# A change to a kernel

A Trainium2 kernel in raw Bass. Each change is traced through the code before it is run; then its result is given, and at the end why.

## The inputs

From the reference program:

~~~python
kernel_name = 'mk_perceiver_d4_seqx_r4_9edc8f'
~~~

The reference program's inputs, by name, type and shape:

~~~text
x: float32 [64, 32, 256]
ctx_1024: float32 [64, 257, 256]
fside_1x1xSxS2_0: float32 [1, 1, 32, 257]
mask_BxS2_ik0: int32 [64, 257]
mask_Bx1x1xS2_bf1: bool [64, 1, 1, 257]
L0_xattn_Wq_c: float32 [256, 256]
L0_xattn_bq_c: float32 [256]
L0_xattn_Wk_s: float32 [256, 256]
L0_xattn_bk_s: float32 [256]
L0_xattn_Wv_s: float32 [256, 256]
L0_xattn_bv_s: float32 [256]
L0_xattn_Wq_s: float32 [256, 256]
L0_xattn_bq_s: float32 [256]
L0_xattn_Wk_c: float32 [256, 256]
L0_xattn_bk_c: float32 [256]
L0_xattn_Wv_c: float32 [256, 256]
L0_xattn_bv_c: float32 [256]
L0_xattn_Wg: float32 [256, 512]
L0_xattn_bg: float32 [256]
L0_attn_w_q: float32 [256, 256]
L0_attn_w_k: float32 [256, 256]
L0_attn_w_v: float32 [256, 256]
L0_attn_w_o: float32 [256, 256]
L0_attn_b_o: float32 [256]
L0_ffn_ln_scale: float32 [256]
L0_ffn_ln_bias: float32 [256]
L0_ffn_attn_w: float32 [256, 256]
L0_ffn_attn_b: float32 [256]
L0_ffn_gate_w: float32 [8, 256]
L0_ffn_w1: float32 [8, 256, 1024]
L0_ffn_b1: float32 [8, 1024]
L0_ffn_w2: float32 [8, 1024, 256]
L0_ffn_b2: float32 [8, 256]
L0_ffn_next_w: float32 [256, 256]
L0_ffn_next_b: float32 [256]
L1_xattn_Wq: float32 [256, 256]
L1_xattn_bq: float32 [256]
L1_xattn_Wk: float32 [256, 256]
L1_xattn_bk: float32 [256]
L1_xattn_Wv: float32 [256, 256]
L1_xattn_bv: float32 [256]
L1_xattn_Wo: float32 [256, 256]
L1_xattn_bo: float32 [256]
L1_attn_Wq: float32 [512, 256]
L1_attn_bq: float32 [512]
L1_attn_Wk: float32 [512, 256]
L1_attn_bk: float32 [512]
L1_attn_Wv: float32 [512, 256]
L1_attn_bv: float32 [512]
L1_attn_Wo: float32 [256, 512]
L1_attn_bo: float32 [256]
L1_ffn_gamma: float32 [256]
L1_ffn_beta: float32 [256]
L1_ffn_w_q: float32 [2048, 256]
L1_ffn_keys: float32 [8, 64, 2, 128]
L1_ffn_key_in: float32 [4096, 256]
L1_ffn_key_out: float32 [4096, 256]
L2_xattn_Wq: float32 [256, 256]
L2_xattn_bq: float32 [256]
L2_xattn_Wk: float32 [256, 256]
L2_xattn_bk: float32 [256]
L2_xattn_Wv: float32 [256, 256]
L2_xattn_bv: float32 [256]
L2_xattn_Wo: float32 [256, 256]
L2_xattn_bo: float32 [256]
L2_attn_q_w: float32 [256, 256]
L2_attn_q_b: float32 [256]
L2_attn_k_w: float32 [256, 256]
L2_attn_k_b: float32 [256]
L2_attn_v_w: float32 [256, 256]
L2_attn_v_b: float32 [256]
L2_attn_o_w: float32 [256, 256]
L2_attn_o_b: float32 [256]
L2_ffn_router_w: float32 [8, 256]
L2_ffn_experts_bias: float32 [8]
L2_ffn_w1: float32 [8, 256, 512]
L2_ffn_w3: float32 [8, 256, 512]
L2_ffn_w2: float32 [8, 512, 256]
L2_ffn_sw1: float32 [1, 256, 512]
L2_ffn_sw3: float32 [1, 256, 512]
L2_ffn_sw2: float32 [1, 512, 256]
L3_xattn_Wq: float32 [256, 16, 16]
L3_xattn_Wk: float32 [256, 16, 16]
L3_xattn_Wv: float32 [256, 16, 16]
L3_xattn_Wo: float32 [16, 16, 256]
L3_attn_W_kqv: float32 [256, 768]
L3_attn_b_kqv: float32 [768]
L3_attn_W_proj: float32 [256, 256]
L3_attn_b_proj: float32 [256]
L3_attn_slopes: float32 [16]
L3_ffn_router_w: float32 [8, 256]
L3_ffn_router_bias: float32 [8]
L3_ffn_sw1: float32 [256, 512]
L3_ffn_sw3: float32 [256, 512]
L3_ffn_sw2: float32 [512, 256]
L3_ffn_ew1: float32 [8, 256, 256]
L3_ffn_ew2: float32 [8, 256, 256]
~~~

## The kernel

This version passes the check below. Parts that the changes do not touch are left out, as marked.

~~~python
from contextlib import ExitStack
import numpy as np
import concourse.bass as bass
from concourse import mybir
from concourse.alu_op_type import AluOpType as ALU
ACT = mybir.ActivationFunctionType
F32 = mybir.dt.float32
BF16 = mybir.dt.bfloat16
I32 = mybir.dt.int32
U8 = mybir.dt.uint8
U32 = mybir.dt.uint32
X = mybir.AxisListType.X
# ... lines 13 to 16 left out
S = 32
KEYS = 257
T = B * S
NT = T // P
# ... lines 21 to 62 left out
    where, at = {}, 0
# ... lines 64 to 68 left out
class Core:
    def __init__(self, nc, inputs, x_sb, const, where, packs):
# ... lines 71 to 74 left out
        self.rows_flat = nc.dram_tensor("rows_by_expert", (REGION_BLOCKS * P, ROW), F32, kind="Internal").ap()
        self.rows_by_expert = self.rows_flat.rearrange("(b p) d -> b p d", p=P)
        self.y_by_choice = nc.dram_tensor("y_by_choice", (DUMP + ROUTED_BLOCKS * P, D), F32, kind="Internal").ap()
        self.rows_cleared = nc.alloc_semaphore("rows_cleared")
    def table(self, name, rows=P):
        at, n = self.where[name]
# ... lines 81 to 107 left out
    engine.nop(nofuse=True)
# ... lines 109 to 113 left out
def after(engine, sem, count, alone=False):
# ... lines 115 to 120 left out
def staged_tiles(engine, turn, count=NT, first=1):
# ... lines 122 to 141 left out
def self_attention(core, tag, rope=False, alibi=False):
# ... lines 143 to 147 left out
    with ExitStack() as ctx:
        def sb(name, shape, dt=F32):
            return ctx.enter_context(nc.sbuf_tensor(f"{tag}_{name}", shape, dt))
        def ps(name, shape):
            return ctx.enter_context(nc.psum_tensor(f"{tag}_{name}", shape, F32))
# ... lines 153 to 234 left out
        def _(pe):
# ... lines 236 to 250 left out
            def turn_rows(i):
                if there(i, -1):
                    pe.wait_ge(s["ctx_normed"], i)
                    after(pe, s["xnT_ready"], i + XA if there(i, XA - 1) else NT)
                if there(i, XA):
                    pe.wait_ge(s["xn_ready"], i + XA + 1)
                    after(pe, s["xnT_ready"], i + XA)
                    after(pe, s["ctxT_ready"], i - 1)
                    for c in range(C):
                        last = nc.tensor.transpose(ps_t[:, 0, c, :], xn[:, c * P:c * P + P], ident)
                if there(i, -1):
                    after(pe, s["ctxT_ready"], i - 1)
                    rows = mixed[:].rearrange("p r g d -> p (r g d)")
                    for c in range(C):
                        last = nc.tensor.transpose(ps_t[:, 1, c, :], rows[:, c * P:c * P + P], ident)
                last.then_inc(s["turned"], 1)
# ... lines 267 to 318 left out
            def turn(i, par):
# ... lines 320 to 325 left out
                if there(i, -1) or there(i, XA):
                    turn_rows(i)
# ... lines 328 to 486 left out
def cross_attention(core, tag, mask=None, mask_type=None):
# ... lines 488 to 490 left out
    with ExitStack() as ctx:
        def sb(name, shape, dt=F32):
            return ctx.enter_context(nc.sbuf_tensor(f"{tag}_{name}", shape, dt))
        def ps(name, shape):
            return ctx.enter_context(nc.psum_tensor(f"{tag}_{name}", shape, F32))
# ... lines 496 to 978 left out
def complex_attention(core, tag):
# ... lines 980 to 984 left out
    with ExitStack() as ctx:
        def sb(name, shape, dt=F32):
            return ctx.enter_context(nc.sbuf_tensor(f"{tag}_{name}", shape, dt))
        def ps(name, shape):
            return ctx.enter_context(nc.psum_tensor(f"{tag}_{name}", shape, F32))
# ... lines 990 to 1240 left out
def gated_cross_attention(core, tag):
# ... lines 1242 to 1244 left out
    with ExitStack() as ctx:
        def sb(name, shape, dt=F32):
            return ctx.enter_context(nc.sbuf_tensor(f"{tag}_{name}", shape, dt))
        def ps(name):
            return ctx.enter_context(nc.psum_tensor(f"{tag}_{name}", [P, 512], F32))
# ... lines 1250 to 1676 left out
def fixed_experts_ffn(core, tag):
# ... lines 1678 to 1680 left out
    U = NT // E
    N = U * P
    w = "L0_ffn_"
    with ExitStack() as ctx:
        def sb(name, shape, dt=F32):
            return ctx.enter_context(nc.sbuf_tensor(f"{tag}_{name}", shape, dt))
        def ps(name, shape):
            return ctx.enter_context(nc.psum_tensor(f"{tag}_{name}", shape, F32))
# ... lines 1689 to 1703 left out
        flatT, xn2T, xaT = sb("flatT", [P, C, N]), sb("xn2T", [P, C, N]), sb("xaT", [P, C, N])
        hT = sb("hT", [P, HC, N])
        eoT = sb("eoT", [P, C, N])
        y = sb("y", [P, U, D])
        ps_t, ps_a = ps("ps_t", [P, 4, P]), ps("ps_a", [P, C, N])
        ps_h = ps("ps_h", [P, HC // 2, 2, N])
        ps_e, ps_y = ps("ps_e", [P, C, N]), ps("ps_y", [P, U, D])
# ... lines 1711 to 1907 left out
def normed_features(core, tag, xnT_all, router=None, prefetch=None):
    nc = core.nc
    E = 8
    with ExitStack() as ctx:
        def sb(name, shape, dt=F32):
            return ctx.enter_context(nc.sbuf_tensor(f"{tag}_{name}", shape, dt))
        def ps(name, shape):
            return ctx.enter_context(nc.psum_tensor(f"{tag}_{name}", shape, F32))
        s = semaphores(nc, tag, """stats_ready mean_ready var_ready rstd_ready xn_ready weights_loaded
            xn_turned xnT_ready bank_read logits_ready logits_kept""")
# ... lines 1918 to 1920 left out
        if router:
            weights, bias_row, kind, gates = router
# ... lines 1923 to 1951 left out
        def _(pe):
# ... lines 1953 to 1960 left out
            def router_logits(slot, i):
                if router:
                    after(pe, s["logits_kept"], i - 1)
# ... lines 1964 to 1970 left out
        def _(act):
# ... lines 1972 to 1977 left out
            def keep_logits(slot, i):
                if router:
                    act.wait_ge(s["logits_ready"], i + 1)
                    nc.scalar.copy(logits[:, i, :], ps_r[:, slot]).then_inc(s["logits_kept"], 1)
            tiles_led(act, keep_xnT, keep_logits)
            if router and kind == "sigmoid":
                act.wait_ge(s["logits_kept"], NT)
                nc.scalar.activation(e[:], logits[:], ACT.Exp, scale=-1.0).then_inc(then["exp_ready"], 1)
            if router and kind == "softmax":
# ... lines 1987 to 1989 left out
        def _(dve):
# ... lines 1991 to 2008 left out
            dve.wait_ge(s["logits_kept"], NT)
            chosen = logits
            if kind == "sigmoid":
# ... lines 2012 to 2025 left out
                last = nc.vector.tensor_tensor(one_hot[:, k], place_f[:, :, k].unsqueeze(2).broadcast_to([P, NT, E]),
                                               core.table("iota")[:, 0:E].unsqueeze(1).broadcast_to([P, NT, E]),
                                               ALU.is_equal)
            step(last, "hot")
            if kind == "softmax":
                step(nc.vector.memset(weigh[:, :, 0], 1.0), "ones")
                step(nc.vector.tensor_tensor(weigh[:, :, 1], top[:, :, 1], top[:, :, 0], ALU.subtract), "gap")
                dve.wait_ge(then["exps"], 1)
            else:
                for k in range(2):
                    step(nc.vector.tensor_tensor(gates[:, :, 0:E], one_hot[:, k], sig[:], ALU.mult),
                         f"picked_{k + 1}")
                    step(nc.vector.tensor_reduce(weigh[:, :, k], gates[:, :, 0:E], X, ALU.add), f"weigh_{k + 1}")
            step(nc.vector.tensor_tensor(total[:], weigh[:, :, 0], weigh[:, :, 1], ALU.add), "total")
            if kind == "sigmoid":
                step(nc.vector.tensor_scalar(enough[:], total[:], 1e-9, None, ALU.is_gt), "enough")
                step(nc.vector.tensor_scalar(total[:], total[:], 1e-9, None, ALU.add), "total_plus")
            step(nc.vector.reciprocal(total[:], total[:]), "inverse")
            step(nc.vector.tensor_tensor(share[:], weigh[:], total[:].unsqueeze(2).broadcast_to([P, NT, 2]),
                                         ALU.mult), "share")
            if kind == "sigmoid":
                step(nc.vector.tensor_scalar(share[:], share[:], 0.5, None, ALU.subtract), "shifted")
                step(nc.vector.tensor_tensor(share[:], share[:], enough[:].unsqueeze(2).broadcast_to([P, NT, 2]),
                                             ALU.mult), "masked")
                step(nc.vector.tensor_scalar(share[:], share[:], 0.5, None, ALU.add), "shared")
            for k in range(2):
                last = nc.vector.tensor_tensor(one_hot[:, k], one_hot[:, k],
                                               share[:, :, k].unsqueeze(2).broadcast_to([P, NT, E]), ALU.mult)
            step(last, "weighed")
            nc.vector.tensor_tensor(gates[:, :, 0:E], one_hot[:, 0], one_hot[:, 1], ALU.add)
            nc.vector.memset(gates[:, :, E], 1.0)
ROUTED_BLOCKS = (2 * T + 8 * (P - 1)) // P
EXPERT_BLOCKS = T // P
REGION_BLOCKS = 8 * EXPERT_BLOCKS + 8
ROW = D + 2
DUMP = 2 * T
class BlockWeights:
    def __init__(self, core, ctx, tag, count, hidden, names, swiglu):
        nc = core.nc
        self.count, self.hidden, self.swiglu, self.ups = count, hidden, swiglu, 2 if swiglu else 1
        self.loaded = nc.alloc_semaphore(f"{tag}_loaded")
        self.up = ctx.enter_context(nc.sbuf_tensor(f"{tag}_w_up", [P, count, self.ups, C, hidden], F32))
        self.down = ctx.enter_context(nc.sbuf_tensor(f"{tag}_w_down", [P, count, hidden // P, D], F32))
        self.views = [core.inputs[k].rearrange("e (c p) n -> e p c n", p=P) for k in names]
        self.all_loaded = 16 * (self.ups + 1) * count
    def load(self, sp, first):
        for e in range(self.count):
            for k in range(self.ups):
                sp.dma_start(self.up[:, e, k], self.views[k][first + e]).then_inc(self.loaded, 16)
            sp.dma_start(self.down[:, e], self.views[self.ups][first + e]).then_inc(self.loaded, 16)
def sorted_experts_ffn(core, tag, router, routed, shared, trailing, out=None):
    nc = core.nc
    E = 8
    RB = ROUTED_BLOCKS
    RING = 4
    GT = 4
    NG = NT // GT
    weights_name, bias_name, kind = router
    order = ([("shared", i) for i in range(NT - trailing)] + [("routed", b) for b in range(RB)]
             + [("shared", i) for i in range(NT - trailing, NT)])
    N = len(order)
    FIRST = NT - trailing
# ... lines 2088 to 2093 stand in the diff
        def ps(name, shape):
            return ctx.enter_context(nc.psum_tensor(f"{tag}_{name}", shape, F32))
        s = semaphores(nc, tag, """stats_ready mean_ready var_ready rstd_ready xn_ready weights_loaded
            xn_turned xnT_ready logits_ready logits_kept tokens_named first_named
            chosen_ready ranked positions_ready experts_ready blocks_ready dump_ready scattered
            turned xsT_ready gate_up_ready up_ready activated hidden_ready hidden_turned hiddenT_ready
            down_ready y_ready home_named home_ready first_added combined x_stored""")
        rows_loaded = [nc.alloc_semaphore(f"{tag}_rows_loaded{k}") for k in range(RING)]
        y_stored = [nc.alloc_semaphore(f"{tag}_y_stored{k}") for k in range(RING)]
        y_loaded = [nc.alloc_semaphore(f"{tag}_y_loaded{k}") for k in range(NG)]
        then = semaphores(nc, tag + "g", """exp_ready one_plus sigmoid_ready chosen_by top_ready place_ready
            placed hot cleared chosen counted ranks picked placed_at
            counts counts_rounded counts_whole blocks_whole blocks_counted block_ends
            block_starts offsets limits expert_past expert_sum expert_capped expert_hot picked_block block_sum
            block_at picked_limit limit_sum slot_scaled slot_row past_limit
            ones gap exps weigh_1 weigh_2 total enough total_plus inverse share shifted masked shared""")
        wr = BlockWeights(core, ctx, tag + "r", E, *routed[1:])
        ws = BlockWeights(core, ctx, tag + "s", 1, *shared[1:])
        rows_by_expert, y_by_choice = core.rows_by_expert, core.y_by_choice
        HMAX = max(wr.hidden, ws.hidden)
        stats, mean, rstd = sb("stats", [P, NT, 6]), sb("mean", [P, NT, 2]), sb("rstd", [P, NT])
        xn_all = sb("xn_all", [P, NT, ROW])
        xs = sb("xs", [P, RING, ROW])
        xsT = sb("xsT", [P, 2, C, P])
        xnT = sb("xnT", [P, KEPT, C, P])
        hidden = sb("hidden", [P, 2, HMAX])
        hiddenT = sb("hiddenT", [P, 2, HMAX // P, P])
        y = sb("y", [P, RING, D])
        if wr.swiglu:
            chosen_y = wr.up[:].rearrange("p e a c n -> p (e a c n)")[:, 0:NT * 2 * D].rearrange(
                "p (i k d) -> p i k d", i=NT, k=2)
        else:
            chosen_y = sb("chosen_y", [P, NT, 2, D])
        rw, rb = sb("rw", [P, C, E]), sb("rb", [P, E])
        logits, by, e = sb("logits", [P, NT, E]), sb("by", [P, NT, E]), sb("e", [P, NT, E])
        sig, picked = sb("sig", [P, NT, E]), sb("picked", [P, 2, GT, E])
        top, place = sb("top", [P, NT, E]), sb("place", [P, NT, E], U32)
        place_f = sb("place_f", [P, NT, 2])
        weigh, share = sb("weigh", [P, NT, 2]), sb("share", [P, NT, 2])
        one_hot = sb("one_hot", [P, 2, NT, E])
        total, enough = sb("total", [P, NT]), sb("enough", [P, NT])
        chosen_in, earlier_in = sb("chosen_in", [P, NT, E]), sb("earlier_in", [P, NT + 1, E])
        rank = sb("rank", [P, GT, E])
        position = sb("position", [P, 2, NT])
        position_u = sb("position_u", [P, 2, NT], U32)
        counts, rounded = sb("counts", [P, E]), sb("rounded", [P, E])
        counts_i, blocks_i = sb("counts_i", [P, E], I32), sb("blocks_i", [P, E], I32)
        blocks, ends, starts = sb("blocks", [P, E]), sb("ends", [P, E]), sb("starts", [P, E])
        offset, limit = sb("offset", [P, E]), sb("limit", [P, E])
        past, expert_hot = sb("past", [P, RB, E]), sb("expert_hot", [P, RB, E])
        expert_of, expert_i = sb("expert_of", [P, RB]), sb("expert_i", [P, RB], I32)
        block_at, block_i = sb("block_at", [P, RB]), sb("block_i", [P, RB], I32)
        limit_at, slot, dump = sb("limit_at", [P, RB]), sb("slot", [P, RB]), sb("dump", [P, RB])
        filled = sb("filled", [P, RB])
        home, home_u = sb("home", [P, RB]), sb("home_u", [P, RB], U32)
        ps_x, ps_g, ps_u = ps("ps_x", [P, 2, 512]), ps("ps_g", [P, 512]), ps("ps_u", [P, 512])
        ps_h, ps_d, ps_l, ps_r = ps("ps_h", [P, 512]), ps("ps_d", [P, 512]), ps("ps_l", [P, 512]), ps("ps_r", [P, 512])
        ps_logits = [ps_l, ps_d]
        COUNTS = slice(NT * E, NT * E + E)
        ident = core.table("ident")
        block = ctx.enter_context(nc.Block())
        def tiles(g):
# ... lines 2156 to 2162 left out
        turned_blocks = [n for n in range(N) if not is_kept(n)]
# ... lines 2164 to 2232 left out
        def _(pe):
# ... lines 2234 to 2239 left out
            def router_logits(i):
                after(pe, s["logits_kept"], i - 1)
                pe.wait_ge(s["xnT_ready"], i + 1)
                for c in range(C):
                    last = nc.tensor.matmul(ps_logits[i % 2][:, 0:E], normed_rowsT(i)[:, c, :], rw[:, c, :], start=(c == 0),
                                            stop=(c == C - 1))
                last.then_inc(s["logits_ready"], 1)
            def ranks(g):
                pe.wait_ge(s["chosen_ready"], g + 1)
                after(pe, then["ranks"], g)
                at = slice(g * GT * E, (g + 1) * GT * E)
                nc.tensor.matmul(ps_r[:, at], core.table("earlier"),
                                 chosen_in[:, tiles(g), :].rearrange("p t e -> p (t e)"), start=True, stop=False)
                last = nc.tensor.matmul(ps_r[:, at], core.table("ones"),
                                        earlier_in[:, tiles(g), :].rearrange("p t e -> p (t e)"), start=False, stop=True)
                if g == NG - 1:
                    last = nc.tensor.matmul(ps_r[:, COUNTS], core.table("ones"), earlier_in[:, NT, :], start=True,
                                            stop=True)
                last.then_inc(s["ranked"], 1)
            def turn_rows(n):
                if is_kept(n):
                    return
                which, i = order[n]
                m = turned_by(n)
                if which == "routed":
                    pe.wait_ge(rows_loaded[i % RING], 16 * (i // RING + 1))
                    rows = xs[:, i % RING, :]
                else:
                    rows = xn_all[:, i, :]
                if m > 1:
                    pe.wait_ge(s["xsT_ready"], m - 1)
                else:
                    pe.wait_ge(s["xnT_ready"], NT)
                for c in range(C):
                    last = nc.tensor.transpose(ps_x[:, m % 2, c * P:c * P + P], rows[:, c * P:c * P + P], ident)
                last.then_inc(s["turned"], 1)
            def expert_of_block(n):
                if not is_routed(n):
                    return slice(0, 1)
                if order[n][1] == 0:
                    pe.wait_ge(s["experts_ready"], 1)
                    pe.wait_ge(wr.loaded, wr.all_loaded)
                k = order[n][1]
                return bass.ds(pe.value_load(expert_i[0:1, k:k + 1], min_val=0, max_val=E - 1), 1)
            def up(n, at):
                w = weights_of(n)
                if n == 0:
                    pe.wait_ge(ws.loaded, ws.all_loaded)
                if is_kept(n):
                    pe.wait_ge(s["xnT_ready"], order[n][1] + 1)
                else:
                    pe.wait_ge(s["xsT_ready"], turned_by(n) + 1)
                after(pe, s["hidden_ready"], n)
                for a, dst in enumerate((ps_g, ps_u)[:w.ups]):
                    for c in range(C):
                        last = nc.tensor.matmul(dst[:, 0:w.hidden], rowsT(n)[:, c, :],
                                                w.up[:, at, a, c, :].rearrange("p e n -> p (e n)"),
                                                start=(c == 0), stop=(c == C - 1))
                    last.then_inc(s["gate_up_ready" if a == 0 else "up_ready"], 1)
            def turn_hidden(n):
                pe.wait_ge(s["hidden_ready"], n + 1)
                after(pe, s["hiddenT_ready"], n)
                for hc in range(weights_of(n).hidden // P):
                    last = nc.tensor.transpose(ps_h[:, hc * P:hc * P + P], hidden[:, n % 2, hc * P:hc * P + P], ident)
                last.then_inc(s["hidden_turned"], 1)
            def down(n, at):
                w = weights_of(n)
                HC = w.hidden // P
                pe.wait_ge(s["hiddenT_ready"], n + 1)
                after(pe, s["y_ready"], n)
                for hc in range(HC):
                    last = nc.tensor.matmul(ps_d[:, 0:D], hiddenT[:, n % 2, hc, :],
# ... lines 2312 to 2340 stand in the diff
        @block.scalar
        def _(act):
            def keep_xnT(i):
                act.wait_ge(s["xn_turned"], i + 1)
                after(act, s["logits_ready"], i - 1)
                nc.scalar.copy(normed_rowsT(i).rearrange("p c n -> p (c n)"), ps_x[:, i % 2, 0:D]).then_inc(
                    s["xnT_ready"], 1)
            def keep_logits(i):
                act.wait_ge(s["logits_ready"], i + 1)
                nc.scalar.copy(logits[:, i, :], ps_logits[i % 2][:, 0:E]).then_inc(s["logits_kept"], 1)
                if kind == "sigmoid" and i % GT == GT - 1:
                    act.wait_ge(s["logits_kept"], i + 1)
                    nc.scalar.activation(e[:, tiles(i // GT)], logits[:, tiles(i // GT)], ACT.Exp, scale=-1.0).then_inc(
                        then["exp_ready"], 1)
            def keep_rowsT(n):
                if is_kept(n):
                    return
                m = turned_by(n)
                act.wait_ge(s["turned"], m + 1)
                if m > 1:
                    read = turned_blocks[m - 2] + 1
                    act.wait_ge(s["gate_up_ready"], read)
                    act.wait_ge(s["up_ready"], swiglu_blocks(read))
                else:
                    act.wait_ge(s["logits_ready"], NT)
                nc.scalar.copy(xsT[:, m % 2].rearrange("p c n -> p (c n)"), ps_x[:, m % 2, 0:D]).then_inc(
                    s["xsT_ready"], 1)
            def activate(n):
                w = weights_of(n)
                act.wait_ge(s["gate_up_ready"], n + 1)
                after(act, s["hidden_turned"], n - 1)
                rows = hidden[:, n % 2, 0:w.hidden]
                if w.swiglu:
                    nc.scalar.activation(rows, ps_g[:, 0:w.hidden], ACT.Silu).then_inc(s["activated"], 1)
                else:
                    nc.scalar.activation(rows, ps_g[:, 0:w.hidden], ACT.Gelu).then_inc(s["hidden_ready"], 1)
            for i in range(NT):
# ... lines 2378 to 2390 stand in the diff
        def _(dve):
            def step(ins, name, n=1):
                ins.then_inc(then[name], 1)
                wait(dve, then[name], n)
            def stats_of(g):
                for i in range(GT * g, GT * g + GT):
                    nc.vector.bn_stats(stats[:, i, :], core.x[:, i, :]).then_inc(s["stats_ready"], 1)
                for i in range(GT * g, GT * g + GT):
                    dve.wait_ge(s["stats_ready"], i + 1)
                    nc.vector.bn_aggr(mean[:, i, :], stats[:, i, :]).then_inc(s["mean_ready"], 1)
            def normed_tiles(g):
                wait(dve, s["rstd_ready"], g + 1)
                for i in range(GT * g, GT * g + GT):
                    nc.vector.tensor_scalar(xn_all[:, i, 0:D], core.x[:, i, :], mean[:, i, 0:1], rstd[:, i:i + 1],
                                            ALU.subtract, ALU.mult).then_inc(s["xn_ready"], 1)
            chosen = sig if kind == "sigmoid" else logits
            def best_two(g):
                at, n = tiles(g), g + 1
                dve.wait_ge(s["weights_loaded"], 32)
                dve.wait_ge(s["logits_kept"], GT * n)
                if kind == "sigmoid":
                    dve.wait_ge(then["exp_ready"], n)
                    step(nc.vector.tensor_scalar(e[:, at], e[:, at], 1.0, None, ALU.add), "one_plus", n)
                    step(nc.vector.reciprocal(sig[:, at], e[:, at]), "sigmoid_ready", n)
                step(nc.vector.tensor_tensor(by[:, at], chosen[:, at], rb[:].unsqueeze(1).broadcast_to([P, GT, E]),
                                             ALU.add), "chosen_by", n)
                for t in range(GT * g, GT * g + GT):
                    last = nc.vector.max(top[:, t, :], by[:, t, :])
                step(last, "top_ready", n)
                for t in range(GT * g, GT * g + GT):
                    last = nc.vector.max_index(place[:, t, :], top[:, t, :], by[:, t, :])
                step(last, "place_ready", n)
                step(nc.vector.tensor_copy(place_f[:, at], place[:, at, 0:2]), "placed", n)
                for k in range(2):
                    last = nc.vector.tensor_tensor(one_hot[:, k, at],
                                                   place_f[:, at, k].unsqueeze(2).broadcast_to([P, GT, E]),
                                                   core.table("iota")[:, 0:E].unsqueeze(1).broadcast_to([P, GT, E]),
                                                   ALU.is_equal)
                step(last, "hot", n)
                step(nc.vector.tensor_tensor(chosen_in[:, at], one_hot[:, 0, at], one_hot[:, 1, at], ALU.add), "chosen", n)
                for t in range(GT * g, GT * g + GT):
                    last = nc.vector.tensor_tensor(earlier_in[:, t + 1], earlier_in[:, t], chosen_in[:, t], ALU.add)
                    if t % GT < GT - 1:
                        step(last, "counted", t + 1 - g)
                last.then_inc(s["chosen_ready"], 1)
                nc.vector.tensor_copy(xn_all[:, at, D], place_f[:, at, 0]).then_inc(s["first_named"], 1)
            def positions(g):
                at, n = tiles(g), g + 1
                dve.wait_ge(s["ranked"], n)
                if g == NG - 1:
                    step(nc.vector.tensor_copy(counts[:], ps_r[:, COUNTS]), "counts")
                step(nc.vector.tensor_tensor(rank[:], ps_r[:, g * GT * E:(g + 1) * GT * E].rearrange(
                    "p (t e) -> p t e", t=GT), core.table("expert_rows").unsqueeze(1).broadcast_to([P, GT, E]),
                                             ALU.add), "ranks", n)
                step(nc.vector.tensor_tensor(picked[:], one_hot[:, :, at],
                                             rank[:].unsqueeze(1).broadcast_to([P, 2, GT, E]), ALU.mult), "picked", n)
                step(nc.vector.tensor_reduce(position[:, :, at], picked[:], X, ALU.add), "placed_at", n)
                nc.vector.tensor_copy(position_u[:, :, at], position[:, :, at]).then_inc(s["positions_ready"], 1)
            def by_block(t):
                return t[:].unsqueeze(1).broadcast_to([P, RB, E])
            def block_table():
                step(nc.vector.tensor_scalar(rounded[:], counts[:], float(P - 1), None, ALU.add), "counts_rounded")
# ... lines 2453 to 2485 left out
            def weigh_chosen():
                if kind == "softmax":
# ... lines 2488 to 2496 left out
            def shares():
                if kind == "softmax":
                    dve.wait_ge(then["exps"], 1)
                step(nc.vector.tensor_tensor(total[:], weigh[:, :, 0], weigh[:, :, 1], ALU.add), "total")
                if kind == "sigmoid":
                    step(nc.vector.tensor_scalar(enough[:], total[:], 1e-9, None, ALU.is_gt), "enough")
                    step(nc.vector.tensor_scalar(total[:], total[:], 1e-9, None, ALU.add), "total_plus")
                step(nc.vector.reciprocal(total[:], total[:]), "inverse")
                step(nc.vector.tensor_tensor(share[:], weigh[:], total[:].unsqueeze(2).broadcast_to([P, NT, 2]),
                                             ALU.mult), "share")
                if kind == "sigmoid":
                    step(nc.vector.tensor_scalar(share[:], share[:], 0.5, None, ALU.subtract), "shifted")
                    step(nc.vector.tensor_tensor(share[:], share[:], enough[:].unsqueeze(2).broadcast_to([P, NT, 2]),
                                                 ALU.mult), "masked")
                    step(nc.vector.tensor_scalar(share[:], share[:], 0.5, None, ALU.add), "shared")
            def name_home(b):
                dve.wait_ge(rows_loaded[b % RING], 16 * (b // RING + 1))
                nc.vector.scalar_tensor_tensor(home[:, b:b + 1], xs[:, b % RING, D:D + 1], expert_of[:, b:b + 1],
                                               xs[:, b % RING, D + 1:D + 2], ALU.not_equal, ALU.add).then_inc(
                                                   s["home_named"], 1)
            def dump_empty(b):
                if b == 0:
                    dve.wait_ge(s["dump_ready"], 1)
                dve.wait_ge(s["home_named"], b + 1)
                nc.vector.scalar_tensor_tensor(home_u[:, b:b + 1], home[:, b:b + 1], filled[:, b:b + 1],
                                               dump[:, b:b + 1], ALU.mult, ALU.add).then_inc(s["home_ready"], 1)
            def gate_hidden(n):
                w = weights_of(n)
                if w.swiglu:
                    dve.wait_ge(s["activated"], swiglu_blocks(n + 1))
                    dve.wait_ge(s["up_ready"], swiglu_blocks(n + 1))
                    nc.vector.tensor_tensor(hidden[:, n % 2, 0:w.hidden], hidden[:, n % 2, 0:w.hidden],
                                            ps_u[:, 0:w.hidden], ALU.mult).then_inc(s["hidden_ready"], 1)
            def keep_hiddenT(n):
                w = weights_of(n)
                dve.wait_ge(s["hidden_turned"], n + 1)
                after(dve, s["down_ready"], n - 1)
                nc.vector.tensor_copy(hiddenT[:, n % 2, 0:w.hidden // P].rearrange("p h n -> p (h n)"),
                                      ps_h[:, 0:w.hidden]).then_inc(s["hiddenT_ready"], 1)
            def keep_y(n, merged):
                which, i = order[n]
                dve.wait_ge(s["down_ready"], n + 1)
                if which == "shared":
                    after(dve, s["combined"], merged)
                    nc.vector.tensor_tensor(core.x[:, i, :], ps_d[:, 0:D], core.x[:, i, :], ALU.add).then_inc(
                        s["y_ready"], 1)
                else:
                    after(dve, y_stored[i % RING], 16 * (i // RING))
                    nc.vector.tensor_copy(y[:, i % RING, :], ps_d[:, 0:D]).then_inc(s["y_ready"], 1)
            def combine(i, n):
                dve.wait_ge(s["y_ready"], n - 1)
                dve.wait_ge(y_loaded[i // GT], 16)
                nc.vector.scalar_tensor_tensor(core.x[:, i, :], chosen_y[:, i, 0, :], share[:, i, 0:1], core.x[:, i, :],
                                               ALU.mult, ALU.add).then_inc(s["first_added"], 1)
                dve.wait_ge(s["first_added"], i + 1)
                nc.vector.scalar_tensor_tensor(core.x[:, i, :], chosen_y[:, i, 1, :], share[:, i, 1:2], core.x[:, i, :],
                                               ALU.mult, ALU.add).then_inc(s["combined"], 1)
            step(nc.vector.memset(earlier_in[:, 0], 0.0), "cleared")
            nc.vector.tensor_copy(xn_all[:, :, D + 1], core.table("twice_token")).then_inc(s["tokens_named"], 1)
            stats_of(0)
            stats_of(1)
            normed_tiles(0)
            stats_of(2)
            normed_tiles(1)
            stats_of(3)
# ... lines 2562 to 2572 stand in the diff
                if n:
                    keep_hiddenT(n - 1)
                if n > 1:
# ... lines 2576 to 2592 stand in the diff
            keep_hiddenT(N - 1)
            keep_y(N - 2, NT)
            keep_y(N - 1, NT)
PH = 8
NK = 64
K8 = 8
EN = PH * K8
def product_key_ffn(core, tag):
    nc = core.nc
    with ExitStack() as whole:
        def keep(name, shape, dt=F32):
            return whole.enter_context(nc.sbuf_tensor(f"{tag}_{name}", shape, dt))
        xnT_all = keep("xnT_all", [P, C, T])
        norm_scale, norm_bias = keep("norm_scale", [P, C]), keep("norm_bias", [P, C])
        folded = keep("folded", [P, C, 2 * PH * NK])
        key_in, key_out = keep("key_in", [P, C, NK // 2, P]), keep("key_out", [P, NK // 2, D])
        units_loaded = nc.alloc_semaphore(f"{tag}_units_loaded")
        normed_and_folded(core, tag + "n", xnT_all, folded, norm_scale, norm_bias, key_in, key_out, units_loaded)
        chosen_units(core, tag + "u", xnT_all, folded, norm_scale, norm_bias, key_in, key_out, units_loaded)
def normed_and_folded(core, tag, xnT_all, folded, norm_scale, norm_bias, key_in, key_out, units_loaded):
    nc = core.nc
    QUADS = NT // 4
    with ExitStack() as ctx:
        def sb(name, shape, dt=F32):
            return ctx.enter_context(nc.sbuf_tensor(f"{tag}_{name}", shape, dt))
        def ps(name, shape):
            return ctx.enter_context(nc.psum_tensor(f"{tag}_{name}", shape, F32))
        s = semaphores(nc, tag, """xn_ready xn_turned bank_read
            keys_loaded gains_loaded folded_ready over_ready over_mean over_var over_rstd scale_ready shift_ready
            bias_ready""")
        w_q, keys = sb("w_q", [P, 2 * PH, D]), sb("keys", [P, 2 * PH, NK])
        gamma, beta = sb("gamma", [P, C]), sb("beta", [P, C])
        mean, rstd = core.next_mean, core.next_rstd
        over, over_mean, over_rstd = sb("over", [P, C, QUADS, 6]), sb("over_mean", [P, C, 2]), sb("over_rstd", [P, C])
        shift = sb("shift", [P, C])
        xn = sb("xn", [P, 4, D])
        ps_t = ps("ps_t", [P, 4, 512])[:, :, 0:C * P].rearrange("p k (c n) -> p k c n", c=C)
        ps_f = ps("ps_f", [P, C, 2 * PH * NK])
        ident = core.table("ident")
        block = ctx.enter_context(nc.Block())
        @block.sync
        def _(sp):
            w_q_rows = core.inputs["L1_ffn_w_q"].rearrange("(a p) d -> p a d", p=P)
            sp.dma_start(keys[:], core.inputs["L1_ffn_keys_by_dim"]).then_inc(s["keys_loaded"], 16)
            sp.dma_start(w_q[:], w_q_rows).then_inc(s["keys_loaded"], 16)
            sp.dma_start(gamma[:], core.inputs["L1_ffn_gamma_col"]).then_inc(s["gains_loaded"], 16)
            sp.dma_start(beta[:], core.inputs["L1_ffn_beta_col"]).then_inc(s["gains_loaded"], 16)
            sp.dma_start(key_in[:], core.inputs["L1_ffn_key_in_by_expert"].rearrange("(c p) j m -> p c j m", p=P)
                         ).then_inc(units_loaded, 16)
            sp.dma_start(key_out[:], core.inputs["L1_ffn_key_out_by_expert"]).then_inc(units_loaded, 16)
            core.load_packs(sp)
        @block.gpsimd
        def _(pool):
            wait(pool, s["over_mean"], C)
            nc.gpsimd.tensor_scalar(over_mean[:, :, 1], over_mean[:, :, 1], EPS, None, ALU.add).then_inc(
                s["over_var"], 1)
            pool.wait_ge(s["over_var"], 1)
            nc.gpsimd.tensor_tensor(over_rstd[:], over_mean[:, :, 1],
                                    core.table("minus_half").broadcast_to([P, C]), ALU.pow).then_inc(s["over_rstd"], 1)
        @block.tensor
        def _(pe):
            for i in range(NT):
# ... lines 2655 to 2698 left out
def chosen_units(core, tag, xnT_all, folded, norm_scale, norm_bias, key_in, key_out, units_loaded):
# ... lines 2700 to 2705 left out
    with ExitStack() as ctx:
        def sb(name, shape, dt=F32):
            return ctx.enter_context(nc.sbuf_tensor(f"{tag}_{name}", shape, dt))
        def ps(name, shape):
            return ctx.enter_context(nc.psum_tensor(f"{tag}_{name}", shape, F32))
# ... lines 2711 to 3034 left out
def packed(d):
    where, used = {}, set()
    for tag, items in PACKS.items():
        at, arrays, where[tag] = 0, [], {}
        for key, kind, name in items:
            a = d[name]
            used.add(name)
            if kind == "matrix":
                a = a.reshape(-1, P, a.shape[1]).transpose(1, 0, 2)
            elif kind == "column":
                a = a.reshape(-1, P).T
            elif kind == "row":
                a = np.broadcast_to(a, (P, a.shape[0]))
            elif kind == "rows":
# ... lines 3049 to 3052 left out
            rows = d[name].shape[0] if kind == "rows" else P
# ... lines 3054 to 3070 left out
        core = Core(nc, inputs, x_sb, const, where, packs)
        core.next_mean = ctx.enter_context(nc.sbuf_tensor("next_mean", [P, NT, 1], F32))
        core.next_rstd = ctx.enter_context(nc.sbuf_tensor("next_rstd", [P, NT, 1], F32))
# ... lines 3074 to 3085 left out
def sublayer(core, n, out):
# ... lines 3087 to 3102 left out
    if n == 8:
        sorted_experts_ffn(core, "l2f", ("L2_ffn_router", "L2_ffn_experts_bias", "softmax"),
# ... lines 3105 to 3114 left out
def laid_out(inputs):
# ... lines 3116 to 3178 left out
    for items in PACKS.values():
        for key, kind, name in items:
# ... lines 3181 to 3184 left out
def kernel(**inputs):
# ... lines 3186 to 3190 left out
    for name, a in arrays.items():
        fed[f"in_{name}_dram"] = a
        aps[name] = nc.dram_tensor(f"in_{name}_dram", a.shape, mybir.dt.from_np(a.dtype), kind="ExternalInput").ap()
    out = nc.dram_tensor("out_0_dram", (T, D), F32, kind="ExternalOutput").ap()
# ... lines 3195 to 3197 left out
~~~

## The check

Each version is built for the chip and then run in the instruction-level simulator with its race detector on. The run must end, and the outputs must be finite and agree with the reference within bounds. A version can fail by a data race, a semaphore race, a deadlock, NaN or inf, wrong values, a read of memory that it has not written, or a refusal by the build. The simulator fills memory that was never written with NaN and refuses most reads of bytes that still belong to an earlier tile.

## Change 1, to the kernel above

~~~diff
--- before.py
+++ after.py
@@ -2088,6 +2088,7 @@
     MERGE = FIRST + RB + 3
     PER = 3
     KEPT = 12 if routed[-1] else NT
+    LED = {8: 0, 13: 1} if kind == "softmax" else {13: 0, 14: 1}
     with ExitStack() as ctx:
         def sb(name, shape, dt=F32):
             return ctx.enter_context(nc.sbuf_tensor(f"{tag}_{name}", shape, dt))
@@ -2312,29 +2313,33 @@
                                             w.down[:, at, hc, :].rearrange("p e n -> p (e n)"),
                                             start=(hc == 0), stop=(hc == HC - 1))
                 last.then_inc(s["down_ready"], 1)
+            at = {}
+            def begin(n):
+                at[n] = expert_of_block(n)
+                up(n, at[n])
+                if n:
+                    turn_hidden(n - 1)
             pe.wait_ge(s["weights_loaded"], 32)
             for i in range(NT):
                 turn_xn(i)
                 if i:
                     router_logits(i - 1)
+                if i in LED:
+                    begin(LED[i])
                 if i == 10:
                     ranks(0)
                 if i == NT - 1:
                     ranks(1)
             router_logits(NT - 1)
-            turn_rows(0)
-            at = {}
             for n in range(N):
-                at[n] = expert_of_block(n)
-                up(n, at[n])
-                if n:
-                    turn_hidden(n - 1)
+                if n >= len(LED):
+                    begin(n)
                 if n + 1 < N:
                     turn_rows(n + 1)
                 if n > 1:
                     down(n - 2, at[n - 2])
-                if n < 2:
-                    ranks(n + 2)
+                if n in (2, 3):
+                    ranks(n)
             turn_hidden(N - 1)
             down(N - 2, at[N - 2])
             down(N - 1, at[N - 1])
@@ -2378,13 +2383,15 @@
                 keep_xnT(i)
                 if i:
                     keep_logits(i - 1)
+                if i in LED:
+                    activate(LED[i])
             keep_logits(NT - 1)
-            keep_rowsT(0)
             for n in range(N):
-                activate(n)
+                if n >= len(LED):
+                    activate(n)
                 if n + 1 < N:
                     keep_rowsT(n + 1)
-                if n == 4 and kind == "softmax":
+                if n == 6 and kind == "softmax":
                     act.wait_ge(then["gap"], 1)
                     nc.scalar.activation(weigh[:, :, 1], weigh[:, :, 1], ACT.Exp).then_inc(then["exps"], 1)
         @block.vector
@@ -2562,11 +2569,17 @@
             normed_tiles(2)
             best_two(0)
             normed_tiles(3)
+            if kind == "softmax":
+                gate_hidden(0)
             positions(0)
             best_two(1)
+            if kind != "softmax":
+                gate_hidden(0)
+            gate_hidden(1)
+            keep_hiddenT(0)
             positions(1)
             best_two(2)
-            for n in range(N):
+            for n in range(len(LED), N):
                 gate_hidden(n)
                 if is_routed(n):
                     name_home(order[n][1])
@@ -2576,17 +2589,17 @@
                     keep_y(n - 2, merged_by(n))
                 if is_routed(n):
                     dump_empty(order[n][1])
-                if n < 2:
-                    positions(n + 2)
-                if n == 0:
+                if n in (2, 3):
+                    positions(n)
+                if n == 2:
                     best_two(3)
-                if n == 2:
+                if n == 4:
                     block_table()
                     block_rows()
-                if n == 3:
+                if n == 5:
                     empty_slots()
                     weigh_chosen()
-                if n == 5:
+                if n == 7:
                     shares()
                 for i in range(merged_by(n), merged_by(n + 1)):
                     combine(i, n)
~~~

### Trace

**Step 1. The hunks, in order.**
- H1: new dict `LED`, `{8: 0, 13: 1}` for softmax, otherwise `{13: 0, 14: 1}`.
- H2 (PE): `begin(n)` = `expert_of_block`, `up`, `turn_hidden(n - 1)`. It is called for blocks 0 and 1 inside the tile loop. `turn_rows(0)` goes, the main loop begins only `n >= 2`, and `ranks(2)`, `ranks(3)` move to n = 2, 3. Banks: `ps_g`, `ps_u`, `ps_h`, `ps_d`, `ps_r`.
- H3 (ACT): `activate(0)` and `activate(1)` move into the tile loop, `keep_rowsT(0)` goes, and the `exps` activation moves from n = 4 to 6.
- H4 (DVE): `gate_hidden(0)`, `gate_hidden(1)`, `keep_hiddenT(0)` move before the loop, which starts at 2.
- H5 (DVE): `positions`, `best_two(3)`, `block_table`, `empty_slots`, `shares` each move two trips later.

**Step 2. Sizes.** `stats_of(0..3)` with `GT = 4` gives NT = 16 and NG = 4. The banks are `ps_x` (2) plus g, u, h, d, l, r: eight, unchanged. No tensor is added. `trailing`, hence `FIRST`, is in no printed line. The diff treats blocks 0 and 1 as shared and kept.

**Step 3. Is block 0's input written at i = 8?** `up(0)` waits `xnT_ready >= 1` and `ws.loaded`. Tile 0 of `xnT` is written by `keep_xnT(0)`, and `up(1)` waits for 2. The `ws.load` call is in omitted lines. The read itself is guarded by its semaphore.

**Step 4. Does the softmax lead-in deadlock?**
- PE i = 8: `turn_xn(8)` needs tile 8 from `normed_tiles(2)`, which DVE issues before `best_two(0)`. `router_logits(7)` needs `logits_kept >= 6`. Then `up(0)` raises `gate_up_ready` to 1 (and `up_ready`, if swiglu).
- ACT i = 8: `keep_xnT(8)`, `keep_logits(7)`, `activate(0)` on `gate_up_ready >= 1`.
- DVE: `best_two(0)` needs `logits_kept` 4, `normed_tiles(3)`, then `gate_hidden(0)`, so `hidden_ready` = 1. `positions(0)` waits `ranked` 1, given at PE i = 10 on `chosen_ready` 1.
- PE i = 13: `up(1)` waits `hidden_ready >= 1`, which comes from a DVE instruction before `positions(0)`. `turn_hidden(0)` gives `hidden_turned` 1.
- DVE: `best_two(1)` needs `logits_kept` 8, `gate_hidden(1)` needs `activate(1)` at ACT i = 13, and `keep_hiddenT(0)` needs `hidden_turned` 1.
- PE i = 15: `ranks(1)` needs `chosen_ready` 2 and `then["ranks"]` 1. Both are reached, and then `positions(1)` proceeds.

No cycle is found.

**Step 5. Sigmoid lead-in.** `begin(0)` at i = 13 and `begin(1)` at i = 14 want `hidden_ready >= 1`. With swiglu that is `gate_hidden(0)` after `positions(0)` and `best_two(1)`, whose needs include `ranked` 1 (i = 10) and `logits_kept` 8. Without swiglu `activate(0)` supplies it directly. This closes too.

**Step 6. Main loop, n = 2 and 3.** PE: `up(2)` on `hidden_ready >= 2`, `turn_hidden(1)` on `hiddenT_ready >= 1`, `turn_rows(3)`, `down(0)`, `ranks(2)` on `chosen_ready` 3 (`best_two(2)`, before the loop) and `then["ranks"]` 2. DVE: `gate_hidden(2)`, `keep_hiddenT(1)`, `keep_y(0)` on `down_ready` 1, `positions(2)` on `ranked` 3, `best_two(3)`. PE n = 3 `ranks(3)` finds `chosen_ready` 4. Values match.

**Step 7. Exps.** DVE n = 5 raises `gap`, ACT n = 6 waits for it after `activate(6)`, and DVE n = 7 `shares` waits `exps`. PE n = 5 and 6 need nothing from `exps`, so it closes. The block table at n = 4 must precede the first routed rows; that depends on the unprinted `trailing`.

**Step 8. Which banks serve both the tile loop and the block loop?** `ps_logits = [ps_l, ps_d]`. Odd router tiles land in `ps_d`, so tile 15 is written to `ps_d[:, 0:E]` by `router_logits(15)`. ACT reads it in `keep_logits(15)`: `nc.scalar.copy(logits[:, i, :], ps_logits[i % 2][:, 0:E])`, raising `logits_kept` to 16. `down(0)` then writes `ps_d[:, 0:D]`, overlapping those columns. What makes `down(0)` follow that ACT read?

**Step 9. Before the change.** ACT ran `keep_logits(15)` and only then `activate(0)`. `up(1)` waits `after(pe, s["hidden_ready"], 1)`, which descends from `activate(0)`. The Trainium skill's PSUM page calls the ScalarE queue strict FIFO, so `hidden_ready >= 1` carried the tile-15 read, and `down(0)` at n = 2 came behind it.

**Step 10. After the change.** The main PE waits up to `down(0)`, with the latest ACT instruction each covers:
- `router_logits(15)`: `logits_kept >= 14`, so `keep_logits(13)`; `xnT_ready >= 16`, so `keep_xnT(15)`, which ACT issues before `keep_logits(14)`.
- `ranks(1)`: `chosen_ready` 2 covers `logits_kept` 8; `then["ranks"]` 1 is `positions(0)`.
- `up(2)`: `hidden_ready >= 2`, from `activate(1)` at ACT i = 13 or 14, at most after `keep_logits(13)`.
- `turn_hidden(1)`: `hidden_ready >= 2` again and `hiddenT_ready >= 1`, from `keep_hiddenT(0)`. Before it DVE has waited for nothing of ACT past `logits_kept` 8 and `activated` 2.
- `turn_rows(3)`: nothing if kept. With blocks 2 and 3 kept, as tiles 2 and 3 fall below `KEPT`, it adds nothing.
- `down(0)`: `hiddenT_ready >= 1`; `after(pe, s["y_ready"], 0)` has count 0.

None reaches `logits_kept` 16. `activate(2)` follows `keep_logits(15)` on ACT, but PE first meets its effect through `hidden_ready >= 3` in `up(3)`, at n = 3, after `down(0)`.

**Step 11. Could the printed order on PE cover it?** PE order places `router_logits(15)` before `down(0)` but says nothing of ACT's read between. `up(2)` takes time and will often hide the gap, yet no semaphore states it. Per the Trainium skill's PSUM page, a TensorE write and a ScalarE read in one bank and quadrant at once is a collision, and engines need a semaphore between them. The even tile 14 uses `ps_l`, which `down` never touches.

**Step 12. The other early banks.** `ps_g`/`ps_u`: `up(1)` waits `hidden_ready` 1 after block 0's reads. `ps_h`: `turn_hidden(1)` waits `hiddenT_ready` 1. `hidden` and `hiddenT` alternate two slots, and blocks 0 and 1 take different ones; `activate(2)` waits `hidden_turned >= 1`. `ps_r`: the `then["ranks"]` chain is intact. These hold.

**Step 13. Weighing.** The lead-in frees `hidden_ready` from implying that the last router logits have left `ps_d`. The missing order exists on every schedule and is met at `down(0)`, before any routed block runs. A race detector working from semaphores should report the PE write of `ps_d` against ACT's tile-15 read. The residual doubt is a detector that sees only accesses overlapping in time. A deadlock from a small `FIRST` is less likely.

Verdict before the run: it fails with a data race (chance of passing: 12 in 100).

### Result

The version failed with a data race.

~~~text
PsumBankConflict: PSUM bank conflict (core 0): Activation READ(l2f_ps_d) and the earlier PE WRITE(l2f_ps_d) both use PSUM bank 5, partitions 0-31, and nothing orders them: the earlier instruction is PE instruction #18537 and engine Activation is only synchronized with PE instructions through #18526.
Prior Instruction I-15836 :  PE Matmult out=[dt.float32@l2f_ps_d_set:[[512, 128], [1, 256]]] in=[dt.float32@l2fs_w_down_set+512:[[1024, 128], [1, 256]], dt.float32@l2f_hiddenT_set+256:[[1024, 128], [1, 128]]] start_tensor_calc=False stop_tensor_calc=False tile_size=(128, 128) tile_position=(0, 0) 
Current Instruction I-19277 : ACT TensorCopy wait:S[l2f_logits_ready]>=16 out=[dt.float32@l2f_logits_set+120:[[128, 128], [1, 8]]] in=[dt.float32@l2f_ps_d_set:[[512, 128], [1, 8]]]  update:S[l2f_logits_kept]++1
~~~

## Trying a fix

Steps 8 to 10 found this fault. `l2f_logits_set+120` is 15 × 8, so the ACT read is `keep_logits(15)`. The PE write at #18537, from `l2fs_w_down_set` and `l2f_hiddenT_set+256`, is the third matmul of `down(0)`. ACT's `l2f_logits_ready` wait covers PE only through #18526.

~~~diff
--- before.py
+++ after.py
@@ -2337,4 +2337,6 @@
                 if n + 1 < N:
                     turn_rows(n + 1)
+                if n == 2:
+                    pe.wait_ge(s["logits_kept"], NT)
                 if n > 1:
                     down(n - 2, at[n - 2])
~~~

Count 16 of `logits_kept` comes only with the tile-15 copy, so every `down` write of `ps_d` follows all router reads. No cycle arises: `router_logits(15)` is already issued, and ACT needs nothing from `down(0)` to reach that copy. The early blocks stay early, and no space is added. The remaining risk is a hidden second fault, chiefly `block_table` at n = 4 if `FIRST`, set by left-out callers, is small. Chance of passing: 85 in 100.

The patched version passed the check.

The pass confirms that one wait removes the reported pair and that no further fault stops this version in the simulator; it was not run on a chip. The patch cures the fault: `down(0)` now follows the tile-15 read. It gives up a start of `down(0)`, and of `ranks(2)` behind it, before that copy. `up(2)` and `turn_hidden(1)` stay ahead of the wait, and the early blocks remain. The printed code shows no other place to mend.

## Why change 1 failed

The deciding rule is the Trainium skill's PSUM page: two engines that use one bank and quadrant need a semaphore between them. Before the change, `hidden_ready >= 1` in `up(1)` carried the tile-15 read, and so did `ranks(3)` at n = 1, through `chosen_ready` 4, `best_two(3)` and `logits_kept` 16.

A chip could be harmed, depending on timing (not run): an overlap raises `PSUM_COLLISION`, and a write landing first replaces the logits.

The trace in hindsight. The forecast was right. Steps 8 to 10 decided it and hold in what they say of `ps_d` and the waits before `down(0)`. Step 9 is incomplete: it names one old protection and omits `ranks(3)` at n = 1, whose `chosen_ready` 4 also implied `logits_kept` 16. Step 5 says that `begin(0)` too wants `hidden_ready >= 1`; only `begin(1)` does, since `up(0)` asks for count 0 and `begin(0)` skips `turn_hidden`. Step 10's remark that blocks 2 and 3 are kept rests on left-out lines, as does step 7's reliance on `trailing`. Step 11's "will often hide the gap" was a guess; in this run PE's write came first. Step 13's doubt about the detector is settled: it reports the pair because "nothing orders them". The patched version's pass settles the deadlock doubt for the simulator.

To carry over. When work is moved ahead of the last reads of a shared PSUM bank, list every wait before the bank's next writer and recount which read each one still covers, including waits that had implied it only through another engine's order.
